# A change to a kernel

A Trainium2 kernel in raw Bass. Each change is traced through the code before it is run; then its result is given, and at the end why.

## The inputs

From the reference program:

~~~python
kernel_name = 'mk_seq_postln_d1_jaxref_r8_74b03e'
~~~

The reference program's inputs, by name, type and shape:

~~~text
L0_attn_x: float32 [8, 1024, 128]
L0_attn_Wq: float32 [128, 128]
L0_attn_bq: float32 [128]
L0_attn_Wk1: float32 [128, 128]
L0_attn_bk1: float32 [128]
L0_attn_Wk2: float32 [128, 128]
L0_attn_bk2: float32 [128]
L0_attn_Wv1: float32 [128, 128]
L0_attn_bv1: float32 [128]
L0_attn_Wv2: float32 [128, 128]
L0_attn_bv2: float32 [128]
L0_attn_g1: float32 [16]
L0_attn_g2: float32 [16]
L0_attn_g3: float32 [16]
L0_attn_g4: float32 [16]
L0_attn_ln_g: float32 [128]
L0_attn_ln_b: float32 [128]
L0_attn_Wo: float32 [128, 128]
L0_attn_bo: float32 [128]
L0_ffn_router_w: float32 [8, 128]
L0_ffn_router_b: float32 [8]
L0_ffn_w1: float32 [8, 128, 512]
L0_ffn_b1: float32 [8, 512]
L0_ffn_w2: float32 [8, 512, 128]
L0_ffn_b2: float32 [8, 128]
L0_ffn_gamma: float32 [128]
L0_ffn_beta: float32 [128]
~~~

## The kernel

This version passes the check below.

~~~python
from contextlib import ExitStack
import concourse.bass as bass
from concourse import mybir
BATCHES, SEQ, C, HEADS, FF = 8, 1024, 128, 16, 512
HEAD = C // HEADS
EPS = 1e-5
TILE = 128
SEQ_TILES = SEQ // TILE
TILES = 4
GROUP = TILES * TILE
SEQ_GROUPS = SEQ // GROUP
GROUPS = BATCHES * SEQ_GROUPS
FCH = FF // 128
XW = C + 2
PERIOD = 4
def build(nc, x, Wq, bq, Wk1, bk1, Wk2, bk2, Wv1, bv1, Wv2, bv2, g1, g2, g3, g4, ln_g, ln_b, Wo, bo,
          w1, b1, w2, b2, gamma, beta, out):
    f32 = mybir.dt.float32
    f32r = mybir.dt.float32r
    ALU = mybir.AluOpType
    ACT = mybir.ActivationFunctionType
    x_v = x.rearrange("b (p t) c -> b p t c", t=SEQ_TILES)
    out_v = out.rearrange("b (p t) c -> b p t c", t=SEQ_TILES)
    ctx = ExitStack()
    with ctx:
        def sb(name, shape, dt=f32):
            return ctx.enter_context(nc.sbuf_tensor(name, shape, dt))
        def bank(name):
            return ctx.enter_context(nc.psum_tensor(name, [128, 512], f32))
        def sem(name):
            return ctx.enter_context(nc.semaphore(name))
        ident = sb("ident", [128, 128])
        ones = sb("ones", [128, 128])
        center = sb("center", [128, 128])
        inv_c = sb("inv_c", [128, 1])
        head_mask = sb("head_mask", [128, 128])
        w_raw = sb("w_raw", [128, 6, 128])
        AqT = sb("AqT", [128, XW])
        A_kv = sb("A_kv", [128, 5, 128])
        WoT = sb("WoT", [128, 128])
        Wog = sb("Wog", [128, 128])
        bv_rows = sb("bv_rows", [128, 3, 128])
        nbv_rows = sb("nbv_rows", [128, 2, 128])
        cols = sb("cols", [128, 4])
        gcols = sb("gcols", [128, 4])
        gmask = sb("gmask", [128, 4, 128])
        lnb_wide = sb("lnb_wide", [128, 128])
        bo_rows = sb("bo_rows", [128, 128])
        u_rows = sb("u_rows", [128, 128])
        w1_sb = sb("w1_sb", [128, FF])
        w1_hi = sb("w1_hi", [128, FF], f32r)
        w1_lo = sb("w1_lo", [128, FF], f32r)
        b1_sb = sb("b1_sb", [128, FCH])
        w2_sb = sb("w2_sb", [128, FCH, C])
        b2_rows = sb("b2_rows", [128, C])
        gamma_rows = sb("gamma_rows", [128, C])
        beta_rows = sb("beta_rows", [128, C])
        eps_col = sb("eps_col", [128, 1])
        warm = sb("warm", [128, 1])
        X = [sb(f"X{i}", [128, SEQ_TILES, XW]) for i in range(2)]
        G_sb = sb("G_sb", [128, XW])
        E_sb = sb("E_sb", [128, 2, 128])
        V_sb = sb("V_sb", [128, 2, 128])
        S_sb = sb("S_sb", [128, 2, 128])
        gv = sb("gv", [128, 2, 128])
        T_sb = sb("T_sb", [128, 2, 128])
        S12 = sb("S12", [128, 128])
        S12g = sb("S12g", [128, 2, 128])
        M_half = sb("M_half", [128, 128])
        M_sb = sb("M_sb", [128, 128])
        PT_sb = sb("PT_sb", [128, XW])
        P_sb = sb("P_sb", [128, XW])
        xT = sb("xT", [128, GROUP])
        zT = sb("zT", [128, GROUP])
        zT_sq = sb("zT_sq", [128, GROUP])
        xu = [sb(f"xu{i}", [128, TILES, C]) for i in range(2)]
        std1 = sb("std1", [128, TILES])
        rstd1 = sb("rstd1", [128, TILES])
        y1 = sb("y1", [128, TILES, C])
        st2 = sb("st2", [128, TILES // 2, 6])
        std2 = sb("std2", [128, TILES])
        rstd2 = sb("rstd2", [128, TILES])
        x1 = sb("x1", [128, TILES, C])
        x1T_hi = sb("x1T_hi", [128, GROUP], f32r)
        x1T_lo = sb("x1T_lo", [128, GROUP], f32r)
        x1b2 = [sb(f"x1b2{i}", [128, TILES, C]) for i in range(2)]
        x1beta = [sb(f"x1beta{i}", [128, TILES, C]) for i in range(2)]
        hT = sb("hT", [128, FCH, GROUP])
        y2 = sb("y2", [128, TILES, C])
        st3 = sb("st3", [128, TILES // 2, 6])
        std3 = sb("std3", [128, TILES])
        rstd3 = sb("rstd3", [128, TILES])
        y2n = sb("y2n", [128, TILES, C])
        y2g = sb("y2g", [128, TILES, C])
        y3 = sb("y3", [128, TILES, C])
        st4 = sb("st4", [128, TILES // 2, 6])
        std4 = sb("std4", [128, TILES])
        rstd4 = sb("rstd4", [128, TILES])
        res = [sb(f"res{i}", [128, TILES, C]) for i in range(2)]
        turn_ps = bank("turn_ps")
        z_ps = bank("z_ps")
        y_ps = bank("y_ps")
        up_ps = [bank("up_ps0"), bank("up_ps1"), bank("up_ps2")]
        down_ps = bank("down_ps")
        prep_ps = bank("prep_ps")
        var_ps = z_ps[:, 0:TILES]
        kv_ps = turn_ps[:, :].rearrange("p (j c) -> p j c", c=128)
        kv_loaded = sem("kv_loaded")
        bv_loaded = sem("bv_loaded")
        qo_loaded = sem("qo_loaded")
        attn_rows = sem("attn_rows")
        ffn_rows = sem("ffn_rows")
        x_loaded = [sem("x_loaded0"), sem("x_loaded1")]
        res_free = [sem("res_free0"), sem("res_free1")]
        const_set = sem("const_set")
        consts = sem("consts")
        kv_turned = sem("kv_turned")
        o_turned = sem("o_turned")
        lnb_ready = sem("lnb_ready")
        WoT_ready = sem("WoT_ready")
        A_ready = sem("A_ready")
        nbv_ready = sem("nbv_ready")
        u_done = sem("u_done")
        masks_ready = sem("masks_ready")
        u_ready = sem("u_ready")
        gram_done = sem("gram_done")
        ev_done = sem("ev_done")
        s_done = sem("s_done")
        pt_done = sem("pt_done")
        p_done = sem("p_done")
        xT_done = sem("xT_done")
        z_done = sem("z_done")
        var_done = sem("var_done")
        y_done = sem("y_done")
        x1T_done = sem("x1T_done")
        up_done = sem("up_done")
        down_done = sem("down_done")
        G_out = sem("G_out")
        PT_out = sem("PT_out")
        P_out = sem("P_out")
        xT_out = sem("xT_out")
        z_out = sem("z_out")
        std1_out = sem("std1_out")
        std2_out = sem("std2_out")
        std3_out = sem("std3_out")
        std4_out = sem("std4_out")
        x1hi_out = sem("x1hi_out")
        relu_out = sem("relu_out")
        EV_out = sem("EV_out")
        S_out = sem("S_out")
        w1_split = sem("w1_split")
        x1lo_out = sem("x1lo_out")
        r1_out = sem("r1_out")
        y1_out = sem("y1_out")
        st2_out = sem("st2_out")
        r2_out = sem("r2_out")
        x1_out = sem("x1_out")
        y2_out = sem("y2_out")
        st3_out = sem("st3_out")
        r3_out = sem("r3_out")
        y2n_out = sem("y2n_out")
        st4_out = sem("st4_out")
        r4_out = sem("r4_out")
        res_out = sem("res_out")
        xu_out = sem("xu_out")
        sq_out = sem("sq_out")
        m_step = sem("m_step")
        M_out = sem("M_out")
        x1b2_out = sem("x1b2_out")
        x1beta_out = sem("x1beta_out")
        y2g_out = sem("y2g_out")
        y3_out = sem("y3_out")
        def wait(eng, s, value):
            if isinstance(value, int) and value <= 0:
                return
            eng.wait_ge(s, value)
        def two(stats, k):
            return stats[:, :, k:6:3]
        def pairs(t, i):
            return t[:, 2 * i:2 * i + 2, :].rearrange("p t c -> p c t")
        def column(v):
            return v.rearrange("(p o) -> p o", o=1)
        def spread(v):
            return v.rearrange("(o c) -> o c", o=1).to_broadcast([128, C])
        def rows(t, n=TILES):
            return t.unsqueeze(1).to_broadcast([128, n, 128])
        def prepare(eng, b1_):
            wait(eng, S_out, b1_)
            wait(eng, pt_done, b1_ - 1)
            k = (b1_ - 1) * 4
            eng.tensor_tensor(gv[:, :, :], V_sb[:, :, :], gmask[:, 0:2, :], ALU.mult).then_inc(m_step, 1)
            eng.tensor_tensor(S12[:, :], S_sb[:, 0, :], S_sb[:, 1, :], ALU.mult).then_inc(m_step, 1)
            wait(eng, m_step, k + 2)
            eng.tensor_tensor(T_sb[:, :, :], S_sb[:, :, :], gv[:, :, :], ALU.mult).then_inc(m_step, 1)
            eng.tensor_tensor(S12g[:, :, :], rows(S12[:, :], 2), gmask[:, 2:4, :], ALU.mult).then_inc(m_step, 1)
            wait(eng, m_step, k + 4)
            eng.tensor_tensor(M_half[:, :], T_sb[:, 0, :], T_sb[:, 1, :], ALU.add).then_inc(M_out, 1)
            wait(eng, M_out, b1_ * 2 - 1)
            eng.tensor_tensor(M_sb[:, :], M_half[:, :], S12g[:, 0, :], ALU.add).then_inc(M_out, 1)
        class Step:
            def __init__(self, c, i=None):
                self.c, self.i = c, i
                self.s = c % PERIOD
                self.n = c if i is None else i * PERIOD + c
                def has(k):
                    return i is not None or 0 <= c + k < GROUPS
                self.cur, self.prev, self.nxt, self.nxt2 = has(0), has(-1), has(1), has(2)
                self.prep = c % 2 == 0 and has(2)
                self.gram = c % 2 == 1 and has(3)
            def seq(self, k):
                q = (self.c + k) // SEQ_GROUPS
                return q if self.i is None else self.i * (PERIOD // SEQ_GROUPS) + q
            def slot(self, k):
                return ((self.s + k) // SEQ_GROUPS) % 2
            def loads(self, k):
                q = (self.c + k) // PERIOD + 1
                return 16 * q if self.i is None else (self.i + q) * 16
        def run_steps(eng, body):
            first, loops = 1, (GROUPS - 4) // PERIOD
            for c in range(-2, first):
                body(Step(c))
            with eng.Fori(0, loops) as i:
                for c in range(first, first + PERIOD):
                    body(Step(c, i))
            for c in range(first + loops * PERIOD, GROUPS + 1):
                body(Step(c))
        ATTN_ROWS = 16 * (5 + 4 + 1)
        FFN_ROWS = 16 * 6
        block = ctx.enter_context(nc.Block())
        @block.sync
        def _(sp):
            def load_x(b, slot):
                sp.dma_start(X[slot][:, :, 0:C], x_v[b, :, :, :]).then_inc(x_loaded[slot], 16)
            for g in range(SEQ_GROUPS):
                sp.sem_inc(res_free[g], 16)
            load_x(0, 0)
            for i, w in enumerate((Wv1, Wv2, Wk1, Wk2)):
                sp.dma_start(w_raw[:, i, :], w[:, :]).then_inc(kv_loaded, 16)
            for i, v in enumerate((bv1, bv2, bv1)):
                sp.dma_start(bv_rows[:, i, :], spread(v)).then_inc(bv_loaded, 16)
            for i, w in enumerate((Wo, Wq)):
                sp.dma_start(w_raw[:, 4 + i, :], w[:, :]).then_inc(qo_loaded, 16)
            load_x(1, 1)
            def pair(b, last):
                for k in range(2):
                    if not last:
                        wait(sp, xu_out, (b + k) * 2 + 2)
                        wait(sp, xT_done, (b + k) * 2 + 2)
                        sp.dma_start(X[k][:, :, 0:C],
                                     x_v[b + (k + 2), :, :, :] if isinstance(b, int) else
                                     x_v[bass.ds(b + (k + 2), 1), :, :, :].rearrange("o p t c -> (o p) t c")
                                     ).then_inc(x_loaded[k], 16)
                    for g in range(SEQ_GROUPS):
                        n = (b + k) * 2 + g
                        wait(sp, res_out, n + 1)
                        o = (out_v[b + k, :, :, :] if isinstance(b, int) else
                             out_v[bass.ds(b + k, 1), :, :, :].rearrange("o p t c -> (o p) t c"))
                        sp.dma_start(o[:, g * TILES:(g + 1) * TILES, :], res[g][:, :, :]).then_inc(res_free[g], 16)
            with sp.Fori(0, BATCHES // 2 - 1) as i:
                pair(i * 2, False)
            pair(BATCHES - 2, True)
            for g in range(SEQ_GROUPS):
                sp.wait_ge(res_free[g], 16 * (BATCHES + 1))
        @block.gpsimd
        def _(pool):
            pool.memset(ident[:, :], 0.0).then_inc(const_set, 1)
            pool.memset(head_mask[:, :], 1.0).then_inc(const_set, 1)
            pool.wait_ge(const_set, 1)
            pool.affine_select(out=ident[:, :], in_=ident[:, :], compare_op=ALU.not_equal, fill=1.0, base=0,
                               pattern=[[-1, 128]], channel_multiplier=1).then_inc(consts, 1)
            for i in range(2):
                pool.memset(X[i][:, :, C:C + 1], 1.0)
                pool.memset(X[i][:, :, C + 1:XW], 0.0)
            pool.memset(ones[:, :], 1.0)
            pool.memset(center[:, :], -1.0 / C)
            pool.memset(inv_c[:, :], 1.0 / C)
            pool.memset(eps_col[:, :], EPS)
            pool.memset(AqT[:, C + 1:XW], 0.0).then_inc(consts, 1)
            pool.wait_ge(const_set, 2)
            blocks = head_mask[:, :].rearrange("p (h j) -> p h j", j=HEAD)
            pool.affine_select(out=blocks, in_=blocks, compare_op=ALU.is_ge, fill=0.0, base=0,
                               pattern=[[-HEAD, HEADS], [0, HEAD]], channel_multiplier=1).then_inc(const_set, 1)
            pool.wait_ge(const_set, 3)
            pool.affine_select(out=blocks, in_=blocks, compare_op=ALU.is_ge, fill=0.0, base=HEAD - 1,
                               pattern=[[HEAD, HEADS], [0, HEAD]], channel_multiplier=-1).then_inc(consts, 1)
            for i, g in enumerate((g1, g3, g4, g2)):
                pool.dma_start(gcols[:, i:i + 1],
                               g.rearrange("(h o) -> h o", o=1).to_broadcast([HEADS, HEAD])).then_inc(attn_rows, 16)
            for dst, v in ((cols[:, 0:1], bk1), (cols[:, 1:2], bk2), (AqT[:, C:C + 1], bq), (cols[:, 2:3], ln_g), (cols[:, 3:4], ln_b)):
                pool.dma_start(dst, column(v)).then_inc(attn_rows, 16)
            pool.dma_start(bo_rows[:, :], spread(bo)).then_inc(attn_rows, 16)
            for dst, v in ((b2_rows, b2[0, :]), (beta_rows, beta), (gamma_rows, gamma)):
                pool.dma_start(dst[:, :], spread(v)).then_inc(ffn_rows, 16)
            pool.dma_start(w1_sb[:, :], w1[0, :, :]).then_inc(ffn_rows, 16)
            with nc.allow_non_contiguous_dma(reason="b1 by columns, once"):
                pool.dma_start(b1_sb[:, :], b1[0, :].rearrange("(k p) -> p k", p=128)).then_inc(ffn_rows, 16)
            pool.dma_start(w2_sb[:, :, :], w2[0, :, :].rearrange("(k p) c -> p k c", p=128)).then_inc(ffn_rows, 16)
            pool.wait_ge(masks_ready, 1)
            def body(st):
                n, s = st.n, st.s
                if st.prep and st.c != -2:
                    prepare(pool, st.seq(2) + 1)
                if st.prev and st.c != GROUPS:
                    wait(pool, y2n_out, n)
                    pool.tensor_tensor(y2g[:, :, :], y2n[:, :, :], rows(gamma_rows[:, :]), ALU.mult).then_inc(y2g_out, 1)
                    wait(pool, y2g_out, n)
                    wait(pool, x1beta_out, n)
                    pool.tensor_tensor(y3[:, :, :], y2g[:, :, :], x1beta[(s - 1) % 2][:, :, :], ALU.add).then_inc(y3_out, 1)
                if st.nxt2:
                    m = n + 2
                    slot, g = st.slot(2), s % 2
                    wait(pool, x_loaded[slot], st.loads(2))
                    if st.c == -2:
                        pool.wait_ge(u_ready, 1)
                    wait(pool, y1_out, m - 1)
                    pool.tensor_tensor(xu[s % 2][:, :, :], X[slot][:, g * TILES:(g + 1) * TILES, 0:C],
                                       rows(u_rows[:, :]), ALU.add).then_inc(xu_out, 1)
                if st.nxt:
                    m = n + 1
                    wait(pool, x1_out, m + 1)
                    if st.c == -1:
                        pool.wait_ge(ffn_rows, FFN_ROWS)
                    wait(pool, y2_out, m - 1)
                    pool.tensor_tensor(x1b2[(s + 1) % 2][:, :, :], x1[:, :, :], rows(b2_rows[:, :]), ALU.add).then_inc(x1b2_out, 1)
                    wait(pool, y3_out, m - 1)
                    pool.tensor_tensor(x1beta[(s + 1) % 2][:, :, :], x1[:, :, :], rows(beta_rows[:, :]), ALU.add).then_inc(x1beta_out, 1)
            run_steps(pool, body)
        @block.scalar
        def _(act):
            act.wait_ge(consts, 2)
            act.activation(warm[:, :], eps_col[:, :], ACT.Sqrt)
            def output_weights():
                act.wait_ge(consts, 2)
                act.wait_ge(attn_rows, ATTN_ROWS)
                act.activation(lnb_wide[:, :], ones[:, :], ACT.Copy, scale=cols[:, 3:4]).then_inc(lnb_ready, 1)
                act.wait_ge(o_turned, 1)
                act.activation(WoT[:, :], down_ps[:, 0:128], ACT.Copy).then_inc(WoT_ready, 1)
                act.activation(Wog[:, :], down_ps[:, 0:128], ACT.Copy, scale=cols[:, 2:3]).then_inc(WoT_ready, 1)
            def std(src, dst, done, scale):
                act.activation(dst[:, :], src, ACT.Sqrt, bias=eps_col[:, :], scale=scale).then_inc(done, 1)
            def relu(st, k):
                n = st.n
                wait(act, up_done, n * FCH + (k + 1))
                act.activation(hT[:, k, :], up_ps[k % 3][:, :], ACT.Relu, bias=b1_sb[:, k:k + 1]).then_inc(relu_out, 1)
            def body(st):
                n, s = st.n, st.s
                if st.c == -2:
                    act.wait_ge(gram_done, 1)
                    act.activation(G_sb[:, :], prep_ps[:, 0:XW], ACT.Copy).then_inc(G_out, 1)
                    output_weights()
                if st.nxt:
                    m = n + 1
                    wait(act, z_done, m + 1)
                    wait(act, var_done, m)
                    act.activation(zT_sq[:, :], z_ps[:, :], ACT.Square, bias=P_sb[:, C:C + 1]).then_inc(sq_out, 1)
                    wait(act, y_done, m)
                    act.activation(zT[:, :], z_ps[:, :], ACT.Identity, bias=P_sb[:, C:C + 1]).then_inc(z_out, 1)
                if st.cur:
                    if st.c == 0:
                        act.wait_ge(ffn_rows, FFN_ROWS)
                    relu(st, 0)
                if st.prev:
                    wait(act, st3_out, n)
                    std(two(st3, 2), std3, std3_out, 1.0 / C)
                if st.cur:
                    relu(st, 1)
                    relu(st, 2)
                    relu(st, 3)
                if st.nxt:
                    wait(act, var_done, n + 2)
                    wait(act, r1_out, n + 1)
                    std(var_ps, std1, std1_out, 1.0)
                if st.nxt2:
                    m = n + 2
                    wait(act, xT_done, m + 1)
                    wait(act, z_done, m)
                    act.activation(xT[:, :], turn_ps[:, :], ACT.Copy).then_inc(xT_out, 1)
                if st.prep:
                    b = st.seq(2)
                    wait(act, pt_done, b + 1)
                    wait(act, p_done, b)
                    act.activation(PT_sb[:, :], prep_ps[:, 0:XW], ACT.Copy).then_inc(PT_out, 1)
                if st.nxt:
                    wait(act, st2_out, n + 2)
                    wait(act, r2_out, n + 1)
                    std(two(st2, 2), std2, std2_out, 1.0 / C)
                if st.prep:
                    b = st.seq(2)
                    wait(act, p_done, b + 1)
                    wait(act, z_done, b * 2)
                    act.activation(P_sb[:, 0:C + 1], prep_ps[:, 0:C + 1], ACT.Copy).then_inc(P_out, 1)
                if st.gram:
                    b = st.seq(3)
                    wait(act, gram_done, b + 1)
                    wait(act, ev_done, b)
                    wait(act, EV_out, b)
                    act.activation(G_sb[:, :], prep_ps[:, 0:XW], ACT.Copy).then_inc(G_out, 1)
                if st.nxt:
                    m = n + 1
                    wait(act, x1T_done, m + 1)
                    wait(act, up_done, m * FCH)
                    wait(act, x1lo_out, m)
                    act.activation(x1T_hi[:, :], turn_ps[:, :], ACT.Copy).then_inc(x1hi_out, 1)
                if st.prev:
                    wait(act, st4_out, n)
                    std(two(st4, 2), std4, std4_out, 1.0 / C)
            run_steps(act, body)
        @block.vector
        def _(dve):
            dve.wait_ge(consts, 1)
            dve.wait_ge(kv_turned, 1)
            dve.tensor_tensor(A_kv[:, 0:2, :], kv_ps[:, 0:2, :], rows(ident[:, :], 2), ALU.add)
            dve.tensor_tensor(A_kv[:, 2, :], kv_ps[:, 0, :], ident[:, :], ALU.add)
            dve.tensor_tensor(A_kv[:, 3:5, :], kv_ps[:, 2:4, :], rows(ident[:, :], 2), ALU.add).then_inc(A_ready, 1)
            dve.wait_ge(consts, 3)
            dve.tensor_tensor(center[:, :], center[:, :], ident[:, :], ALU.add)
            dve.wait_ge(bv_loaded, 16 * 3)
            dve.tensor_scalar(nbv_rows[:, :, :], bv_rows[:, 1:3, :], float(SEQ), None, ALU.mult).then_inc(nbv_ready, 1)
            dve.wait_ge(attn_rows, ATTN_ROWS)
            for i in range(4):
                dve.tensor_scalar(gmask[:, i, :], head_mask[:, :], gcols[:, i:i + 1], 1.0 / (SEQ * SEQ), ALU.mult, ALU.mult)
            dve.wait_ge(qo_loaded, 16 * 2)
            dve.tensor_tensor(AqT[:, 0:C], w_raw[:, 5, :], ident[:, :], ALU.add).then_inc(masks_ready, 1)
            def u_row():
                dve.wait_ge(u_done, 1)
                dve.tensor_tensor(u_rows[:, :], y_ps[:, 0:C], bo_rows[:, :], ALU.add).then_inc(u_ready, 1)
            def stats(t, st, done):
                for i in range(TILES // 2):
                    last = dve.bn_stats(st[:, i, :], pairs(t, i))
                last.then_inc(done, 1)
            def normalize(dst, src, st, rstd, done):
                for t in range(TILES):
                    last = dve.tensor_scalar(dst[:, t, :], src[:, t, :], st[:, t // 2, 3 * (t % 2) + 1:3 * (t % 2) + 2],
                                             rstd[:, t:t + 1], ALU.subtract, ALU.mult)
                last.then_inc(done, 1)
            def body(st):
                n, s = st.n, st.s
                if st.prev:
                    wait(dve, down_done, n)
                    wait(dve, x1b2_out, n)
                    dve.tensor_tensor(y2[:, :, :], down_ps[:, :].rearrange("p (t c) -> p t c", c=C),
                                      x1b2[(s - 1) % 2][:, :, :], ALU.add).then_inc(y2_out, 1)
                    wait(dve, y2_out, n)
                    stats(y2, st3, st3_out)
                if st.prep:
                    b = st.seq(2)
                    if st.c == -2:
                        dve.wait_ge(nbv_ready, 1)
                    wait(dve, ev_done, b + 1)
                    wait(dve, s_done, b)
                    wait(dve, M_out, b * 2)
                    dve.scalar_tensor_tensor(out=E_sb[:, :, :].rearrange("p j c -> p (j c)"),
                                             in0=bv_rows[:, 0:2, :].rearrange("p j c -> p (j c)"),
                                             scalar=G_sb[:, C:C + 1], in1=prep_ps[:, 0:256],
                                             op0=ALU.mult, op1=ALU.add)
                    dve.tensor_tensor(V_sb[:, :, :].rearrange("p j c -> p (j c)"), prep_ps[:, 256:512],
                                      nbv_rows[:, :, :].rearrange("p j c -> p (j c)"), ALU.add).then_inc(EV_out, 1)
                if st.c == -2:
                    u_row()
                if st.c == -1:
                    dve.wait_ge(ffn_rows, FFN_ROWS)
                    dve.tensor_copy(w1_hi[:, :], w1_sb[:, :]).then_inc(w1_split, 1)
                    dve.wait_ge(w1_split, 1)
                    dve.tensor_tensor(w1_lo[:, :], w1_sb[:, :], w1_hi[:, :].bitcast(f32), ALU.subtract).then_inc(w1_split, 1)
                if st.prev:
                    wait(dve, std3_out, n)
                    dve.reciprocal(rstd3[:, :], std3[:, :]).then_inc(r3_out, 1)
                    wait(dve, r3_out, n)
                    normalize(y2n, y2, st3, rstd3, y2n_out)
                if st.prep:
                    b = st.seq(2)
                    wait(dve, EV_out, b + 1)
                    wait(dve, s_done, b + 1)
                    for j in range(2):
                        last = dve.scalar_tensor_tensor(out=S_sb[:, j, :], in0=V_sb[:, 1 - j, :],
                                                        scalar=cols[:, j:j + 1],
                                                        in1=prep_ps[:, j * 128:(j + 1) * 128],
                                                        op0=ALU.mult, op1=ALU.add)
                    last.then_inc(S_out, 1)
                if st.c == -2:
                    prepare(dve, 1)
                if st.nxt:
                    m = n + 1
                    wait(dve, std1_out, m + 1)
                    dve.reciprocal(rstd1[:, :], std1[:, :]).then_inc(r1_out, 1)
                    wait(dve, r1_out, m + 1)
                    wait(dve, y_done, m + 1)
                    wait(dve, xu_out, m + 1)
                    for t in range(TILES):
                        last = dve.scalar_tensor_tensor(out=y1[:, t, :], in0=y_ps[:, t * C:(t + 1) * C],
                                                        scalar=rstd1[:, t:t + 1], in1=xu[(s + 1) % 2][:, t, :],
                                                        op0=ALU.mult, op1=ALU.add)
                    last.then_inc(y1_out, 1)
                    wait(dve, y1_out, m + 1)
                    stats(y1, st2, st2_out)
                if st.nxt:
                    m = n + 1
                    wait(dve, std2_out, m + 1)
                    dve.reciprocal(rstd2[:, :], std2[:, :]).then_inc(r2_out, 1)
                    wait(dve, r2_out, m + 1)
                    wait(dve, x1T_done, m)
                    wait(dve, x1beta_out, m)
                    normalize(x1, y1, st2, rstd2, x1_out)
                if st.c == GROUPS:
                    wait(dve, y2n_out, n)
                    dve.tensor_tensor(y2g[:, :, :], y2n[:, :, :], rows(gamma_rows[:, :]), ALU.mult).then_inc(y2g_out, 1)
                    wait(dve, y2g_out, n)
                    dve.tensor_tensor(y3[:, :, :], y2g[:, :, :], x1beta[(s - 1) % 2][:, :, :], ALU.add).then_inc(y3_out, 1)
                if st.prev:
                    wait(dve, y3_out, n)
                    stats(y3, st4, st4_out)
                if st.nxt:
                    m = n + 1
                    wait(dve, x1hi_out, m + 1)
                    wait(dve, up_done, m * FCH)
                    dve.tensor_tensor(x1T_lo[:, :], turn_ps[:, :], x1T_hi[:, :].bitcast(f32), ALU.subtract).then_inc(x1lo_out, 1)
                if st.prev:
                    wait(dve, std4_out, n)
                    dve.reciprocal(rstd4[:, :], std4[:, :]).then_inc(r4_out, 1)
                    wait(dve, r4_out, n)
                    wait(dve, res_free[(s - 1) % 2], st.seq(-1) * 16 + 16)
                    normalize(res[(s - 1) % 2], y3, st4, rstd4, res_out)
            run_steps(dve, body)
        @block.tensor
        def _(pe):
            def mm(o, lhsT, rhs, start=True, stop=True, **kw):
                return pe.matmul(o, lhsT, rhs, start=start, stop=stop, **kw)
            def turn_kv():
                pe.wait_ge(consts, 1)
                pe.wait_ge(kv_loaded, 16 * 4)
                for i in range(4):
                    last = pe.transpose(kv_ps[:, i, :], w_raw[:, i, :], ident[:, :])
                last.then_inc(kv_turned, 1)
            def turn_o():
                pe.wait_ge(qo_loaded, 16 * 2)
                pe.transpose(down_ps[:, 0:128], w_raw[:, 4, :], ident[:, :]).then_inc(o_turned, 1)
                pe.wait_ge(lnb_ready, 1)
                pe.wait_ge(WoT_ready, 2)
                mm(y_ps[:, 0:C], lnb_wide[:, :], WoT[:, :]).then_inc(u_done, 1)
            def gram(b1_, m, slot):
                wait(pe, x_loaded[slot], m)
                wait(pe, P_out, b1_ - 1)
                for t in range(SEQ_TILES):
                    last = mm(prep_ps[:, 0:XW], X[slot][:, t, 0:C], X[slot][:, t, :],
                              start=(t == 0), stop=(t == SEQ_TILES - 1))
                last.then_inc(gram_done, 1)
            def up(n, k):
                if isinstance(n, int) and n == 0:
                    pe.wait_ge(w1_split, 2)
                wait(pe, x1hi_out, n + 1)
                if k >= 3:
                    wait(pe, relu_out, n * FCH + (k - 2))
                part = slice(k * 128, (k + 1) * 128)
                mm(up_ps[k % 3][:, :], w1_hi[:, part], x1T_hi[:, :], start=True, stop=False)
                mm(up_ps[k % 3][:, :], w1_lo[:, part], x1T_hi[:, :], start=False, stop=False)
                wait(pe, x1lo_out, n + 1)
                mm(up_ps[k % 3][:, :], w1_hi[:, part], x1T_lo[:, :], start=False, stop=True).then_inc(up_done, 1)
            def attention_matrix(b):
                wait(pe, M_out, (b + 1) * 2)
                mm(prep_ps[:, 0:XW], M_sb[:, :], AqT[:, :], start=True, stop=False)
                mm(prep_ps[:, C:C + 1], S12g[:, 1, :], ones[:, 0:1], start=False, stop=True).then_inc(pt_done, 1)
            def body(st):
                n, s = st.n, st.s
                if st.c == -2:
                    turn_kv()
                    pe.wait_ge(consts, 2)
                    gram(1, 16, 0)
                    pe.wait_ge(A_ready, 1)
                if st.prep:
                    b = st.seq(2)
                    wait(pe, G_out, b + 1)
                    mm(prep_ps[:, 0:256], G_sb[:, 0:C], A_kv[:, 0:2, :].rearrange("p j c -> p (j c)"))
                    mm(prep_ps[:, 256:512], G_sb[:, C:C + 1].to_broadcast([128, 128]),
                       A_kv[:, 1:3, :].rearrange("p j c -> p (j c)")).then_inc(ev_done, 1)
                if st.c == -2:
                    turn_o()
                if st.nxt:
                    m = n + 1
                    wait(pe, xT_out, m + 1)
                    wait(pe, P_out, st.seq(1) + 1)
                    wait(pe, std1_out, m)
                    mm(z_ps[:, :], P_sb[:, 0:C], xT[:, :]).then_inc(z_done, 1)
                if st.cur:
                    up(n, 0)
                    up(n, 1)
                if st.prep:
                    b = st.seq(2)
                    wait(pe, EV_out, b + 1)
                    for j in range(2):
                        last = mm(prep_ps[:, j * 128:(j + 1) * 128], A_kv[:, 3 + j, :], E_sb[:, j, :])
                    last.then_inc(s_done, 1)
                if st.cur:
                    up(n, 2)
                    up(n, 3)
                if st.nxt:
                    m = n + 1
                    wait(pe, z_out, m + 1)
                    wait(pe, sq_out, m + 1)
                    for t in range(TILES):
                        last = mm(z_ps[:, t:t + 1], zT_sq[:, t * TILE:(t + 1) * TILE], inv_c[:, :])
                    last.then_inc(var_done, 1)
                    wait(pe, y1_out, m)
                    for t in range(TILES):
                        last = mm(y_ps[:, t * C:(t + 1) * C], zT[:, t * TILE:(t + 1) * TILE], Wog[:, :])
                    last.then_inc(y_done, 1)
                if st.c == -2:
                    pe.wait_ge(masks_ready, 1)
                if st.c == -1:
                    pe.wait_ge(u_ready, 1)
                if st.nxt2:
                    m = n + 2
                    slot, g = st.slot(2), s % 2
                    wait(pe, x_loaded[slot], st.loads(2))
                    wait(pe, x1lo_out, n + 1)
                    for t in range(TILES):
                        last = pe.transpose(turn_ps[:, t * TILE:(t + 1) * TILE], X[slot][:, g * TILES + t, 0:C], ident[:, :])
                    last.then_inc(xT_done, 1)
                if st.cur:
                    wait(pe, relu_out, n * FCH + FCH)
                    wait(pe, y2_out, n)
                    for t in range(TILES):
                        if t == 2 and st.prep:
                            attention_matrix(st.seq(2))
                        for k in range(FCH):
                            last = mm(down_ps[:, t * C:(t + 1) * C], hT[:, k, t * TILE:(t + 1) * TILE], w2_sb[:, k, :],
                                      start=(k == 0), stop=(k == FCH - 1))
                    last.then_inc(down_done, 1)
                elif st.prep:
                    attention_matrix(st.seq(2))
                if st.prep:
                    b = st.seq(2)
                    wait(pe, PT_out, b + 1)
                    mm(prep_ps[:, 0:C], PT_sb[:, 0:C], center[:, :])
                    mm(prep_ps[:, C:C + 1], center[:, :], PT_sb[:, C:C + 1]).then_inc(p_done, 1)
                if st.gram:
                    gram(st.seq(3) + 1, st.loads(3), st.slot(3))
                if st.nxt:
                    m = n + 1
                    wait(pe, x1_out, m + 1)
                    wait(pe, xT_out, min(n + 3, GROUPS) if isinstance(n, int) else n + 3)
                    for t in range(TILES):
                        last = pe.transpose(turn_ps[:, t * TILE:(t + 1) * TILE], x1[:, t, :], ident[:, :])
                    last.then_inc(x1T_done, 1)
            run_steps(pe, body)
_ATTN = ['x', 'Wq', 'bq', 'Wk1', 'bk1', 'Wk2', 'bk2', 'Wv1', 'bv1', 'Wv2', 'bv2', 'g1', 'g2', 'g3', 'g4',
         'ln_g', 'ln_b', 'Wo', 'bo']
_FFN = ['w1', 'b1', 'w2', 'b2', 'gamma', 'beta']
_INS = ['L0_attn_' + n for n in _ATTN] + ['L0_ffn_' + n for n in _FFN]
def kernel(**inputs):
    import numpy as _np
    import concourse.bacc as _bacc
    from concourse import mybir as _mybir
    from concourse.bass_utils import run_bass_kernel_spmd as _run
    nc = _bacc.Bacc("TRN2", target_bir_lowering=False, num_devices=1)
    arrays, args = {}, []
    for name in _INS:
        a = _np.ascontiguousarray(inputs[name])
        arrays[f"in_{name}"] = a
        args.append(nc.dram_tensor(f"in_{name}", a.shape, _mybir.dt.from_np(a.dtype), kind="ExternalInput").ap())
    out = nc.dram_tensor("out_0", (BATCHES, SEQ, C), _mybir.dt.float32, kind="ExternalOutput").ap()
    build(nc, *args, out)
    r = _run(nc, [arrays], core_ids=[0])
    return r.results[0]["out_0"]
~~~

## The check

Each version is built for the chip and then run in the instruction-level simulator with its race detector on. The run must end, and the outputs must be finite and agree with the reference within bounds. A version can fail by a data race, a semaphore race, a deadlock, NaN or inf, wrong values, a read of memory that it has not written, or a refusal by the build. The simulator fills memory that was never written with NaN and refuses most reads of bytes that still belong to an earlier tile.

## Change 1, to the kernel above

~~~diff
--- before.py
+++ after.py
@@ -107,6 +107,8 @@
         kv_ps = turn_ps[:, :].rearrange("p (j c) -> p j c", c=128)
         kv_loaded = sem("kv_loaded")
         bv_loaded = sem("bv_loaded")
+        bk_loaded = sem("bk_loaded")
+        ln_loaded = sem("ln_loaded")
         qo_loaded = sem("qo_loaded")
         attn_rows = sem("attn_rows")
         ffn_rows = sem("ffn_rows")
@@ -204,7 +206,8 @@
                 self.n = c if i is None else i * PERIOD + c
                 def has(k):
                     return i is not None or 0 <= c + k < GROUPS
-                self.cur, self.prev, self.nxt, self.nxt2 = has(0), has(-1), has(1), has(2)
+                self.cur, self.prev, self.prev2 = has(0), has(-1), has(-2)
+                self.nxt, self.nxt2 = has(1), has(2)
                 self.prep = c % 2 == 0 and has(2)
                 self.gram = c % 2 == 1 and has(3)
             def seq(self, k):
@@ -216,15 +219,15 @@
                 q = (self.c + k) // PERIOD + 1
                 return 16 * q if self.i is None else (self.i + q) * 16
         def run_steps(eng, body):
-            first, loops = 1, (GROUPS - 4) // PERIOD
+            first, loops = 2, (GROUPS - 5) // PERIOD
             for c in range(-2, first):
                 body(Step(c))
             with eng.Fori(0, loops) as i:
                 for c in range(first, first + PERIOD):
                     body(Step(c, i))
-            for c in range(first + loops * PERIOD, GROUPS + 1):
+            for c in range(first + loops * PERIOD, GROUPS + 2):
                 body(Step(c))
-        ATTN_ROWS = 16 * (5 + 4 + 1)
+        ATTN_ROWS = 16 * (4 + 1)
         FFN_ROWS = 16 * 6
         block = ctx.enter_context(nc.Block())
         @block.sync
@@ -238,6 +241,8 @@
                 sp.dma_start(w_raw[:, i, :], w[:, :]).then_inc(kv_loaded, 16)
             for i, v in enumerate((bv1, bv2, bv1)):
                 sp.dma_start(bv_rows[:, i, :], spread(v)).then_inc(bv_loaded, 16)
+            for dst, v in ((cols[:, 0:1], bk1), (cols[:, 1:2], bk2)):
+                sp.dma_start(dst, column(v)).then_inc(bk_loaded, 16)
             for i, w in enumerate((Wo, Wq)):
                 sp.dma_start(w_raw[:, 4 + i, :], w[:, :]).then_inc(qo_loaded, 16)
             load_x(1, 1)
@@ -286,9 +291,7 @@
             for i, g in enumerate((g1, g3, g4, g2)):
                 pool.dma_start(gcols[:, i:i + 1],
                                g.rearrange("(h o) -> h o", o=1).to_broadcast([HEADS, HEAD])).then_inc(attn_rows, 16)
-            for dst, v in ((cols[:, 0:1], bk1), (cols[:, 1:2], bk2), (AqT[:, C:C + 1], bq), (cols[:, 2:3], ln_g), (cols[:, 3:4], ln_b)):
-                pool.dma_start(dst, column(v)).then_inc(attn_rows, 16)
-            pool.dma_start(bo_rows[:, :], spread(bo)).then_inc(attn_rows, 16)
+            pool.dma_start(AqT[:, C:C + 1], column(bq)).then_inc(attn_rows, 16)
             for dst, v in ((b2_rows, b2[0, :]), (beta_rows, beta), (gamma_rows, gamma)):
                 pool.dma_start(dst[:, :], spread(v)).then_inc(ffn_rows, 16)
             pool.dma_start(w1_sb[:, :], w1[0, :, :]).then_inc(ffn_rows, 16)
@@ -327,11 +330,13 @@
             run_steps(pool, body)
         @block.scalar
         def _(act):
+            for dst, v in ((cols[:, 2:3], column(ln_g)), (cols[:, 3:4], column(ln_b)), (bo_rows[:, :], spread(bo))):
+                act.dma_start(dst, v).then_inc(ln_loaded, 16)
             act.wait_ge(consts, 2)
             act.activation(warm[:, :], eps_col[:, :], ACT.Sqrt)
             def output_weights():
                 act.wait_ge(consts, 2)
-                act.wait_ge(attn_rows, ATTN_ROWS)
+                act.wait_ge(ln_loaded, 16 * 3)
                 act.activation(lnb_wide[:, :], ones[:, :], ACT.Copy, scale=cols[:, 3:4]).then_inc(lnb_ready, 1)
                 act.wait_ge(o_turned, 1)
                 act.activation(WoT[:, :], down_ps[:, 0:128], ACT.Copy).then_inc(WoT_ready, 1)
@@ -416,13 +421,15 @@
             dve.tensor_tensor(center[:, :], center[:, :], ident[:, :], ALU.add)
             dve.wait_ge(bv_loaded, 16 * 3)
             dve.tensor_scalar(nbv_rows[:, :, :], bv_rows[:, 1:3, :], float(SEQ), None, ALU.mult).then_inc(nbv_ready, 1)
-            dve.wait_ge(attn_rows, ATTN_ROWS)
-            for i in range(4):
-                dve.tensor_scalar(gmask[:, i, :], head_mask[:, :], gcols[:, i:i + 1], 1.0 / (SEQ * SEQ), ALU.mult, ALU.mult)
-            dve.wait_ge(qo_loaded, 16 * 2)
-            dve.tensor_tensor(AqT[:, 0:C], w_raw[:, 5, :], ident[:, :], ALU.add).then_inc(masks_ready, 1)
+            def factors():
+                dve.wait_ge(attn_rows, ATTN_ROWS)
+                for i in range(4):
+                    dve.tensor_scalar(gmask[:, i, :], head_mask[:, :], gcols[:, i:i + 1], 1.0 / (SEQ * SEQ), ALU.mult, ALU.mult)
+                dve.wait_ge(qo_loaded, 16 * 2)
+                dve.tensor_tensor(AqT[:, 0:C], w_raw[:, 5, :], ident[:, :], ALU.add).then_inc(masks_ready, 1)
             def u_row():
                 dve.wait_ge(u_done, 1)
+                dve.wait_ge(ln_loaded, 16 * 3)
                 dve.tensor_tensor(u_rows[:, :], y_ps[:, 0:C], bo_rows[:, :], ALU.add).then_inc(u_ready, 1)
             def stats(t, st, done):
                 for i in range(TILES // 2):
@@ -435,13 +442,6 @@
                 last.then_inc(done, 1)
             def body(st):
                 n, s = st.n, st.s
-                if st.prev:
-                    wait(dve, down_done, n)
-                    wait(dve, x1b2_out, n)
-                    dve.tensor_tensor(y2[:, :, :], down_ps[:, :].rearrange("p (t c) -> p t c", c=C),
-                                      x1b2[(s - 1) % 2][:, :, :], ALU.add).then_inc(y2_out, 1)
-                    wait(dve, y2_out, n)
-                    stats(y2, st3, st3_out)
                 if st.prep:
                     b = st.seq(2)
                     if st.c == -2:
@@ -455,7 +455,27 @@
                                              op0=ALU.mult, op1=ALU.add)
                     dve.tensor_tensor(V_sb[:, :, :].rearrange("p j c -> p (j c)"), prep_ps[:, 256:512],
                                       nbv_rows[:, :, :].rearrange("p j c -> p (j c)"), ALU.add).then_inc(EV_out, 1)
+                if st.prev:
+                    wait(dve, down_done, n)
+                    wait(dve, x1b2_out, n)
+                    dve.tensor_tensor(y2[:, :, :], down_ps[:, :].rearrange("p (t c) -> p t c", c=C),
+                                      x1b2[(s - 1) % 2][:, :, :], ALU.add).then_inc(y2_out, 1)
+                    wait(dve, y2_out, n)
+                    stats(y2, st3, st3_out)
+                if st.prep:
+                    b = st.seq(2)
+                    if st.c == -2:
+                        dve.wait_ge(bk_loaded, 16 * 2)
+                    wait(dve, EV_out, b + 1)
+                    wait(dve, s_done, b + 1)
+                    for j in range(2):
+                        last = dve.scalar_tensor_tensor(out=S_sb[:, j, :], in0=V_sb[:, 1 - j, :],
+                                                        scalar=cols[:, j:j + 1],
+                                                        in1=prep_ps[:, j * 128:(j + 1) * 128],
+                                                        op0=ALU.mult, op1=ALU.add)
+                    last.then_inc(S_out, 1)
                 if st.c == -2:
+                    factors()
                     u_row()
                 if st.c == -1:
                     dve.wait_ge(ffn_rows, FFN_ROWS)
@@ -467,17 +487,14 @@
                     dve.reciprocal(rstd3[:, :], std3[:, :]).then_inc(r3_out, 1)
                     wait(dve, r3_out, n)
                     normalize(y2n, y2, st3, rstd3, y2n_out)
-                if st.prep:
-                    b = st.seq(2)
-                    wait(dve, EV_out, b + 1)
-                    wait(dve, s_done, b + 1)
-                    for j in range(2):
-                        last = dve.scalar_tensor_tensor(out=S_sb[:, j, :], in0=V_sb[:, 1 - j, :],
-                                                        scalar=cols[:, j:j + 1],
-                                                        in1=prep_ps[:, j * 128:(j + 1) * 128],
-                                                        op0=ALU.mult, op1=ALU.add)
-                    last.then_inc(S_out, 1)
+                if st.prev2:
+                    wait(dve, std4_out, n - 1)
+                    dve.reciprocal(rstd4[:, :], std4[:, :]).then_inc(r4_out, 1)
+                    wait(dve, r4_out, n - 1)
+                    wait(dve, res_free[s % 2], st.seq(-2) * 16 + 16)
+                    normalize(res[s % 2], y3, st4, rstd4, res_out)
                 if st.c == -2:
+                    dve.wait_ge(masks_ready, 1)
                     prepare(dve, 1)
                 if st.nxt:
                     m = n + 1
@@ -514,12 +531,6 @@
                     wait(dve, x1hi_out, m + 1)
                     wait(dve, up_done, m * FCH)
                     dve.tensor_tensor(x1T_lo[:, :], turn_ps[:, :], x1T_hi[:, :].bitcast(f32), ALU.subtract).then_inc(x1lo_out, 1)
-                if st.prev:
-                    wait(dve, std4_out, n)
-                    dve.reciprocal(rstd4[:, :], std4[:, :]).then_inc(r4_out, 1)
-                    wait(dve, r4_out, n)
-                    wait(dve, res_free[(s - 1) % 2], st.seq(-1) * 16 + 16)
-                    normalize(res[(s - 1) % 2], y3, st4, rstd4, res_out)
             run_steps(dve, body)
         @block.tensor
         def _(pe):
~~~

### Trace

1. The diff in order.
   - Two semaphores, `bk_loaded` and `ln_loaded`, are added.
   - `Step` gains `prev2`.
   - `run_steps` peels up to step 1, loops `(GROUPS - 5) // PERIOD` times, and ends at GROUPS + 1.
   - `ATTN_ROWS` becomes 16 * 5.
   - SP loads `cols[:, 0:2]`. Pool keeps `gcols` and the `bq` column. ACT loads `cols[:, 2:4]` and `bo_rows`.
   - `output_weights` and `u_row` wait on `ln_loaded`.
   - The gmask and AqT work becomes `factors()`, called in step -2.
   - In DVE's body, E/V goes ahead of the y2 block and S goes ahead of the y2n block.
   - The res block (rstd4, y3, st4, res) moves from the end of the step to the middle of the next step, after y2n.
   - DVE waits `masks_ready` before `prepare(dve, 1)`.

2. Step ranges. GROUPS is 16, so loops = 11 // 4 = 2. The peeled steps are -2..1, the loop covers 2..5 and 6..9, and the tail is 10..17. In the loop every `has` is true: step 2 has prev2 = group 0, and step 9 has group 12 for gram. All lie inside 0..15. For c=2, i=0, `loads(2)` is q = 4//4+1 = 2, so 32, which is the second load of slot 0 for group 4. For c=4, s=0, `slot(2)` is 1 and group 6 is sequence 3, slot 1. Step 17 has only prev2 (group 15). The indices hold.

3. DMA counts. `attn_rows` receives four gcols loads and one `bq`, 80 = `ATTN_ROWS`. `bk_loaded` receives 32 and is awaited at 32. `ln_loaded` receives 48 and is awaited at 48. Each wait takes the full total, so no partial count can pass it. The writers of `cols` touch separate columns. DVE reads columns 0 and 1 after `bk_loaded`, and ACT reads 2 and 3 after `ln_loaded`. `bo_rows` is read after `ln_loaded`. No read comes before its load.

4. Could step -2 deadlock? PE issues kv, gram, E/V, then `turn_o`, which needs `lnb_ready` and `WoT_ready` from ACT. ACT needs only `gram_done`, `ln_loaded` and `o_turned`. DVE gives `EV_out`, PE gives `s_done`, DVE writes S, runs `factors()`, then `u_row` with `u_done` already issued. PE's `masks_ready` wait comes after `s_done`, and Pool's wait before its body needs nothing from Pool beyond work already issued. No cycle.

5. Are gmask and AqT visible? `masks_ready` rides on the last DVE op of `factors()`, after the four gmask ops on the FIFO engine. DVE waits for it before `prepare`, Pool before its body, and PE before `attention_matrix`. The Trainium skill's VectorE page warns that the pipeline drain does not make a same-engine read-after-write safe; the new wait answers that for gmask.

6. E/V and S earlier, at step 2. E/V waits `ev_done` 2, which PE issues at the head of step 2 after `G_out` 2, copied by ACT in step 1. Nothing there needs DVE's y2 of step 2. S waits `s_done` 2, behind PE's up(2,0) and up(2,1), which need x1hi and x1lo from step 1. ACT's relu and std3 need `st3_out`, which DVE gives before S. No cycle arises, and `M_out` still guards V_sb.

7. The delayed res and SP. Group n-2 is normalized at step n. SP loads sequence 3 after `res_out` reaches 2, produced in step 3. PE first needs that load at gram in step 3, at the end of its step, and DVE's res at step 3 depends on std4 of step 2. This gets tighter but does not close a cycle. `res_free[s % 2]` with `st.seq(-2) * 16 + 16`: step 2 gives 16, the initial increment; step 4 gives 32, after one store. Correct.

8. std4 and st4. ACT rewrites std4 in step n after `st4_out` reaches n. DVE issues that stats op after its prev2 block, and has waited `r4_out` n-1 after the reciprocal. So std4 is read before it is rewritten. DVE's read of st4 follows its producer through ACT and `std4_out`.

9. y3 is the remaining buffer. It has a single copy. Does Pool's next write of y3 wait for DVE's delayed read? Step 2, DVE: `normalize(y2n, y2, st3, rstd3, y2n_out)` for group 1 raises `y2n_out` to 2; then come the waits on `std4_out` 1, the reciprocal, `r4_out` 1 and `res_free`, and `normalize(res[s % 2], y3, st4, rstd4, res_out)`, which reads y3 of group 0.
   Step 2, Pool: after `prepare`, `wait(pool, y2n_out, n)` with n = 2, write y2g, `wait(pool, y2g_out, n)`, `wait(pool, x1beta_out, n)`, then write y3 for group 1. `y2g_out` and `x1beta_out` are Pool's own increments.

10. Could another Pool wait cover it? `prepare(pool, 2)` waits `S_out` 2 and `pt_done`, and `S_out` precedes the res block on DVE. The previous step's waits (`x1_out`, `y2_out`, `y3_out`, `x_loaded`, `y1_out`) all name DVE work of step 1 or earlier, or Pool's own. No Pool wait ahead of the write names `res_out`, `r4_out` or any DVE event after the read.
    In the old order the read ended step n-1 on DVE and `y2n_out` of step n came behind it, so that wait covered the reuse. Now `y2n_out` comes before the read.

11. Does an order exist the other way? DVE's read does not wait for `y3_out` 2; that wait follows later, before `stats(y3, ...)`. So Pool's write and DVE's read are unordered both ways. The Trainium skill's overview says engines run in parallel and synchronize only by semaphores. The overlap is also near in time: Pool has one y2g op of 512 elements before y3, while DVE has a reciprocal, waits and four normalize ops.
    It repeats in steps 2 to 15; at step 16 DVE writes y3 itself, in order.

12. Remaining places. y_ps: PE's first y matmuls, in step -1, follow `attention_matrix` of step -2, which waits `M_out` 2, after `u_row` on DVE. x1beta and x1b2 keep their indices. The res store still follows `res_out`.

13. Weighing: the build, the prologue and the semaphore counts hold, and no cycle was found. The y3 reuse is unordered on every schedule from step 2, and it is the first fault met. Wrong values could follow if Pool wins, but the race detector should stop at the unordered accesses first. The forecast is a data race on y3 between Pool's add and DVE's delayed normalize.

Verdict before the run: it fails with a data race (chance of passing: 4 in 100).

### Result

The version failed with a data race.

~~~text
RaceCondition: Single-core race (core 0)
WRITE(y3) without proper synchronization with prior op READ(y3) which is DVE instruction #90, but this WRITE is only synchronized with DVE instructions through #88.
Prior Instruction I-1120 : DVE TensorScalarPtr wait:S[res_free0]>=R[DVE_tmp_1117] out=[dt.float32@res0_set:[[512, 128], [1, 128]]] in=[dt.float32@y3_set:[[512, 128], [1, 128]], dt.float32@st4_set+1:[[12, 128], [1, 1]], dt.float32@rstd4_set:[[4, 128], [1, 1]]] op0=AluOpType.subtract reverse0=False op1=AluOpType.mult reverse1=False apply_transpose=False is_tensor_scalar_addr=False is_scalar_tensor_tensor=False is_tensor_tensor_scan=False negate_second_output=False 
Current Instruction I-254 :  PL TensorTensor wait:S[x1beta_out]>=R[Pool_tmp_248] out=[dt.float32@y3_set:[[512, 128], [1, 512]]] in=[dt.float32@y2g_set:[[512, 128], [1, 512]], dt.float32@x1beta1_set:[[512, 128], [1, 512]]] op=AluOpType.add  update:S[y3_out]++1
~~~

## Trying a fix

Step 9 found this fault: Pool's I-254 is the `y3` write, and DVE's I-1120, instruction #90, is the delayed `normalize` read, with Pool ordered only through #88. Before writing, Pool must wait for `res_out` to reach n - 1, the completion of group n - 2's last read.

~~~diff
--- before.py
+++ after.py
@@ -309,4 +309,5 @@
                     wait(pool, y2g_out, n)
                     wait(pool, x1beta_out, n)
+                    wait(pool, res_out, n - 1)
                     pool.tensor_tensor(y3[:, :, :], y2g[:, :, :], x1beta[(s - 1) % 2][:, :, :], ALU.add).then_inc(y3_out, 1)
                 if st.nxt2:
~~~

`res_out` n - 1 rides on the last of the four reads of group n - 2, so Pool's write follows them all. At step 1 the value is 0 and the wait is skipped. The new risk is a cycle, but DVE's res block in step n needs std4 of step n - 1 and an older store, not Pool's y3 of step n. At step 16 DVE's own `y2g_out` wait orders the write. A hidden second fault remains the main doubt. Chance of passing: 91 in 100.

The patched version passed the check.

The run confirms that a wait for `res_out` n - 1 closes the race and brings no deadlock or hidden fault in the simulator; the patched version was not run on a chip. It cures the fault and orders no access needlessly early: the last of the four reads posts the count. It gives up the overlap of Pool's `y3` add, and of Pool's work behind it, with DVE's res block. A second `y3` buffer is another place to mend, untried.

## Why change 1 failed

The deciding rule, from the code and the Trainium skill's overview, is that engines run in parallel and only semaphores order them. Before the change DVE's read ended step n-1, ahead of `y2n_out` n, so Pool's wait on that count protected `y3`. A chip could be harmed too: if Pool wins, which a hold of DVE at `res_free` in a later step would favour, a group's result takes the next group's `y3` (not run).

The trace in hindsight. Steps 9 and 10 decided it: no Pool wait ahead of the write names an event behind the moved read.

Step 6 is false in "E/V waits `ev_done` 2", "after `G_out` 2" and "S waits `s_done` 2". At step 2, `st.seq(2)` is 4 // 2 = 2, so each count is b + 1 = 3; `gram` at step 1 does supply `G_out` 3. Its "ACT's relu and std3 need `st3_out`" is too wide: `relu(st, 0)` stands ahead of that wait, and of the relus only the three queued behind it are held by it, with `std3`.

Step 10 is false in "`prepare(pool, 2)` waits `S_out` 2": the call has `st.seq(2) + 1` = 3 and waits `S_out` 3. Its "all name DVE work of step 1 or earlier, or Pool's own" also miscounts `x_loaded`, an SP load; at step 1 it asks for 16, an initial load, and covers nothing. Step 4's "ACT needs only `gram_done`, `ln_loaded` and `o_turned`" leaves out `consts` 2, which Pool posts without waiting on another engine.

The conclusions survive. The patched version's pass settles, in the simulator, the doubts about cycles, the prologue and the late SP load.

To carry over. When a read of a reused buffer is moved later on its engine, check every wait by which the next writer relied on the old position: a signal that used to follow the read may now precede it.
